# A change to a kernel

A Trainium2 kernel in raw Bass. Each change is traced through the code before it is run; then its result is given, and at the end why.

## The inputs

The reference program's inputs, by name, type and shape:

~~~text
r_user_features: int32 [512, 1]
r_candidate_features: int32 [512, 1]
r_recent_features: int32 [512, 50]
L0_rec_user_emb: float32 [12500, 128]
L0_rec_cand_emb: float32 [2500, 128]
L0_rec_recent_emb: float32 [50, 2500, 128]
L0_rec_gru_W_ih: float32 [384, 128]
L0_rec_gru_W_hh: float32 [384, 128]
L0_rec_gru_b_ih: float32 [384]
L0_rec_gru_b_hh: float32 [384]
L0_rec_att_W1: float32 [512, 32]
L0_rec_att_b1: float32 [32]
L0_rec_att_a1: float32 []
L0_rec_att_W2: float32 [32, 32]
L0_rec_att_b2: float32 [32]
L0_rec_att_a2: float32 []
L0_rec_att_W3: float32 [32, 1]
L0_rec_att_b3: float32 [1]
L0_rec_aug_Wr: float32 [256, 128]
L0_rec_aug_br: float32 [128]
L0_rec_aug_Wu: float32 [256, 128]
L0_rec_aug_bu: float32 [128]
L0_rec_aug_Wh: float32 [256, 128]
L0_rec_aug_bh: float32 [128]
L0_rec_dnn_W1: float32 [384, 128]
L0_rec_dnn_b1: float32 [128]
L0_rec_bn1_g: float32 [128]
L0_rec_bn1_b: float32 [128]
L0_rec_dnn_a1: float32 []
L0_rec_dnn_W2: float32 [128, 64]
L0_rec_dnn_b2: float32 [64]
L0_rec_bn2_g: float32 [64]
L0_rec_bn2_b: float32 [64]
L0_rec_dnn_a2: float32 []
L0_rec_dnn_W3: float32 [64, 1]
L0_rec_dnn_b3: float32 [1]
~~~

## The kernel

This version passes the check below. Parts that the changes do not touch are left out, as marked.

~~~python
import concourse.bass as bass
from concourse import mybir
from contextlib import ExitStack
B = 512
P = 128
NC = B // P
T = 50
CANDS = 2500
USERS = 12500
H2 = 64
A = 32
G = P // A
LAG = 5
FIRST = LAG + 1
RING = 8
AHEAD = 4
LOOPS = (T - FIRST - AHEAD) // RING
WHOLE = T - LAG
HALVES = (slice(0, B // 2), slice(B // 2, B))
EPS = 1e-5
(IH_R, IH_Z, IH_N, HH_R, HH_Z, HH_N, AUG_R, AUG_U, AUG_H, BN1_G, BN1_B, ATT_B1, ATT_B2,
 BN2_G, BN2_B, ATT_A1, ATT_A2, DNN_A1, DNN_A2, ATT_B3, DNN_B3, SMALL) = range(22)
(W_IR, W_IZ, W_IN, W_HR, W_HZ, W_HN, W_ARX, W_AUX, W_AHX, W_ARH, W_AUH, W_AHH,
 W_DU, W_DC, W_DH, WEIGHTS) = range(16)
SPLIT = W_AHH
INPUT = W_IN + 1
def recommender(nc, recent_idx, user_idx, cand_idx, user_emb, cand_emb, recent_emb,
# ... lines 28 to 31 left out
    ALU = mybir.AluOpType
    ACT = mybir.ActivationFunctionType
    with ExitStack() as ctx:
        def sb(name, shape, dt=fp32):
            return ctx.enter_context(nc.sbuf_tensor(name, shape, dt))
        def sem(name):
            return ctx.enter_context(nc.semaphore(name))
# ... lines 39 to 43 left out
        bias_z = sb("bias_z", [P, 1])
# ... lines 45 to 56 left out
        identity = sb("identity", [P, P])
# ... lines 58 to 66 left out
        fix_idx = sb("fix_idx", [P, 2, NC], i32)
        rows = sb("rows", [P, RING, NC, P])
        fix_rows = sb("fix_rows", [P, 2, NC, P])
        x_hi = sb("x_hi", [P, 2, B], fp32r)
        x_lo = sb("x_lo", [P, 2, B], fp32r)
        user_t = sb("user_t", [P, B])
        cand_t = sb("cand_t", [P, B])
# ... lines 74 to 81 left out
        zh = sb("zh", [P, B])
        zn = sb("zn", [P, B])
        hc = sb("hc", [P, G, B])
# ... lines 85 to 92 left out
        score_all = sb("score_all", [P, 2, G, B])
        score_dram = nc.dram_tensor("score_dram", [G, B], fp32, kind="Internal").ap()
# ... lines 95 to 97 left out
        ar = sb("ar", [P, B])
        au = sb("au", [P, B])
        su = sb("su", [P, B])
        rh = sb("rh", [P, B])
        hhat = sb("hhat", [P, B])
        keep = sb("keep", [P, B])
        take = sb("take", [P, B])
        dy = sb("dy", [P, B])
        dn = sb("dn", [P, B])
        stats = sb("stats", [P, 2, 6])
        aggr = sb("aggr", [P, 2])
        eps = sb("eps", [P, 1])
        pace = sb("pace", [P, 1])
        table_touch = sb("table_touch", [P, 1])
        std = sb("std", [P, 1])
        rstd = sb("rstd", [P, 1])
# ... lines 114 to 119 left out
        def bank(name):
            return ctx.enter_context(nc.psum_tensor(name, [P, B], fp32))
        ps_r, ps_z, ps_nx, ps_nh = bank("ps_r"), bank("ps_z"), bank("ps_nx"), bank("ps_nh")
        ps_x, ps_att, ps_au = bank("ps_x"), bank("ps_att"), bank("ps_au")
        ps_a = bank("ps_a")
# ... lines 125 to 129 left out
        idx_step, idx_ready, idx_copied = map(sem, ("idx_step", "idx_ready", "idx_copied"))
        gathered = [sem(f"gathered{s}") for s in range(RING)]
        fix_gathered = [sem("user_gathered"), sem("cand_gathered")]
        paced = sem("paced")
        aug_zeroed, table_loaded = map(sem, ("aug_zeroed", "table_loaded"))
        setup_step, w_ready, bias_ready, gru_zeroed = map(
            sem, ("setup_step", "w_ready", "bias_ready", "gru_zeroed"))
        fix_turned, fix_copied, cand_done, att_c_ready, att_w_ready = map(
            sem, ("fix_turned", "fix_copied", "cand_done", "att_c_ready", "att_w_ready"))
        x_turned, x_hi_ready, x_lo_ready = map(sem, ("x_turned", "x_hi_ready", "x_lo_ready"))
        nx_done, r_done, nh_done, z_done = map(sem, ("nx_done", "r_done", "nh_done", "z_done"))
        r_ready, z_ready, n_ready = map(sem, ("r_ready", "z_ready", "n_ready"))
        rhn_ready, n_pre_ready, zh_ready, zn_ready = map(sem, ("rhn_ready", "n_pre_ready", "zh_ready", "zn_ready"))
        h_ready, h_hi_ready, h_lo_ready, hc_ready = map(sem, ("h_ready", "h_hi_ready", "h_lo_ready", "hc_ready"))
        att1_done, att2_done, att3_done = map(sem, ("att1_done", "att2_done", "att3_done"))
# ... lines 145 to 147 left out
        spread = [sem(f"spread{j}") for j in range(G)]
        ar_done, au_done, ah_done = map(sem, ("ar_done", "au_done", "ah_done"))
        ar_ready, au_ready, hhat_ready = map(sem, ("ar_ready", "au_ready", "hhat_ready"))
        ah_hi_ready, ah_lo_ready = map(sem, ("ah_hi_ready", "ah_lo_ready"))
        rh_ready, su_ready, keep_ready, take_ready, ah_ready, constants_set = map(
            sem, ("rh_ready", "su_ready", "keep_ready", "take_ready", "ah_ready", "constants_set"))
# ... lines 154 to 156 left out
        def col(c, parts=P):
            return sm[0:parts, c:c + 1]
        def exists(i, k):
            return 0 <= RING * i + k < T if isinstance(i, int) else True
        def count(eng, semaphore, value):
            if not isinstance(value, int) or value > 0:
                eng.wait_ge(semaphore, value)
        def ends_group(i, k):
            return exists(i, k) and (k % G == G - 1 or (isinstance(i, int) and RING * i + k == T - 1))
        def scores_at_once(i, k):
            return ends_group(i, k - 1) and exists(i, k) and not opening(i, k)
        def scores_later(i, k):
            return ends_group(i, k - 2) and not scores_at_once(i, k - 1)
        def group(i, k):
            return (RING // G) * i + k // G
        def opening(i, k):
            return isinstance(i, int) and RING * i + k < LAG
        def pieces(gru):
            if gru:
                return ((slice(0, B), ps_a, ps_a),)
            return (HALVES[0], ps_a, ps_nh), (HALVES[1], ps_z, ps_nx)
        def aug_count(s, piece=1):
            if isinstance(s, int) and s >= WHOLE:
                return WHOLE + 2 * (s - WHOLE) + piece + 1
            return s + 1
        def run(eng, step):
            for k in range(FIRST):
                step(0, k)
            with eng.Fori(0, LOOPS) as i:
                for k in range(FIRST, FIRST + RING):
                    step(i, k)
            for k in range(FIRST, T + LAG - RING * LOOPS):
                step(LOOPS, k)
        LEFT, RIGHT = HALVES
# ... lines 191 to 193 left out
        def _(sp):
            sp.dma_start(idx_raw[:, 0:T, :], recent_idx).then_inc(idx_loaded, 16)
            sp.dma_start(fix_raw[:, 0, :], user_idx).then_inc(fix_idx_loaded, 16)
            sp.dma_start(fix_raw[:, 1, :], cand_idx).then_inc(fix_idx_loaded, 16)
            sp.dma_start(w[:, 0:INPUT, :], weights[:, 0:INPUT, :]).then_inc(input_w_loaded, 16)
            sp.dma_start(w[:, INPUT:SPLIT, :], weights[:, INPUT:SPLIT, :]).then_inc(w_loaded, 16)
            sp.dma_start(sm[:], small).then_inc(small_loaded, 16)
            sp.dma_start(w[:, SPLIT:WEIGHTS, :], weights[:, SPLIT:WEIGHTS, :]).then_inc(rest_w_loaded, 16)
            sp.dma_start(w1[:], att_w1).then_inc(att_loaded, 16)
            sp.dma_start(d2[:], dnn_w2).then_inc(dnn_loaded, 16)
            sp.dma_start(d3[:], dnn_w3).then_inc(dnn_loaded, 16)
            sp.dma_start(bias_rows[:], dnn_bias).then_inc(dnn_loaded, 16)
            sp.wait_ge(diag_cleared, 2)
            for j in range(G):
                block_j = slice(A * j, A * (j + 1))
                sp.dma_start(w2_diag[block_j, block_j], att_w2).then_inc(att_loaded, 16)
                sp.dma_start(w3_diag[block_j, j:j + 1], att_w3).then_inc(att_loaded, 16)
            for g in range(-(-T // G)):
                sp.wait_ge(score_ready, g + 1)
                for j in range(G):
                    count(sp, spread[j], 16 * g)
                sp.dma_start(score_dram, score[:]).then_inc(score_stored, 16)
                sp.wait_ge(score_stored, 16 * g + 16)
                count(sp, su_ready, G * g - G)
                for j in range(min(G, T - G * g)):
                    sp.dma_start(score_all[:, g % 2, j, :], score_dram[j:j + 1, :].broadcast_to([P, B]))\
                        .then_inc(spread[j], 16)
            sp.wait_ge(y_ready, 2)
            sp.dma_start(out, y[:]).then_inc(stored, 16)
            sp.wait_ge(stored, 16)
        @block.gpsimd
        def _(pool):
            nc.gpsimd.iota(idx_off[:], pattern=[[CANDS, T + 2], [0, NC]], base=0,
                           channel_multiplier=0).then_inc(offsets_made, 1)
            nc.gpsimd.memset(identity[:], 0.0).then_inc(identity_step, 1)
            pool.wait_ge(identity_step, 1)
            nc.gpsimd.affine_select(out=identity[:], in_=identity[:], compare_op=ALU.not_equal, fill=1.0,
                                    base=0, pattern=[[-1, P]], channel_multiplier=1).then_inc(identity_step, 1)
            def place_indices(i, k):
                half = (k // AHEAD) % 2
                if not (isinstance(i, int) and RING * i + k < 2 * AHEAD):
                    last = k - AHEAD - 1
                    pool.wait_ge(gathered[last % RING], 16 * NC * (i + last // RING + 1))
                nc.gpsimd.tensor_copy(idx_now[:, half], idx_all[:, bass.ds(RING * i + k, AHEAD), :])\
                    .then_inc(idx_copied, 1)
            def gather(i, k, chunks=range(NC)):
                for c in chunks:
                    nc.gpsimd.indirect_dma_start(
                        rows[:, k % RING, c, :], None, recent_emb,
                        bass.IndirectOffsetOnAxis(ap=idx_now[:, (k // AHEAD) % 2, k % AHEAD, c:c + 1], axis=0))\
                        .then_inc(gathered[k % RING], 16)
            def gather_fixed(f, table):
                for c in range(NC):
                    nc.gpsimd.indirect_dma_start(
                        fix_rows[:, f, c, :], None, table,
                        bass.IndirectOffsetOnAxis(ap=fix_idx[:, f, c:c + 1], axis=0)).then_inc(fix_gathered[f], 16)
            pool.wait_ge(idx_ready, 1)
            place_indices(0, 0)
            pool.wait_ge(idx_copied, 1)
            gather(0, 0)
            pool.wait_ge(idx_ready, 3)
            place_indices(0, AHEAD)
            pool.wait_ge(idx_copied, 2)
            for k in range(1, AHEAD):
                gather(0, k)
            gather_fixed(1, cand_emb)
            def step(i, k):
                t = RING * i + k
                if (k + 1) % AHEAD == 0 and exists(i, k + 1 + AHEAD):
                    place_indices(i, k + 1 + AHEAD)
                    pool.wait_ge(idx_copied, (RING // AHEAD) * i + (k + 1) // AHEAD + 2)
                if exists(i, k + AHEAD):
                    if not opening(i, k):
                        pool.wait_ge(h_ready, t)
                        count(pool, paced, t - LAG)
                        nc.gpsimd.tensor_tensor(pace[:], identity[:, 0:1], identity[:, 0:1], ALU.mult).then_inc(paced, 1)
                    elif k == AHEAD:
                        pool.wait_ge(h_ready, 1)
                    gather(i, k + AHEAD)
                if isinstance(i, int) and t == T - AHEAD:
                    gather_fixed(0, user_emb)
            run(pool, step)
        @block.scalar
        def _(act):
            def split_x(i, k):
                act.wait_ge(x_turned, RING * i + k + 1)
                nc.scalar.activation(x_hi[:, k % 2, :], ps_x[:], ACT.Copy).then_inc(x_hi_ready, 1)
            act.wait_ge(constants_set, 1)
            nc.scalar.activation(table_touch[:], eps[:], ACT.Sigmoid).then_inc(table_loaded, 1)
            act.wait_ge(table_loaded, 1)
            split_x(0, 0)
            act.wait_ge(small_loaded, 16)
            act.wait_ge(bias_ready, 4)
            def make_score(g):
                act.wait_ge(att3_done, g + 1)
                count(act, score_stored, 16 * g)
                nc.scalar.activation(score[:], ps_att[0:G, :], ACT.Sigmoid, bias=col(ATT_B3, G))\
                    .then_inc(score_ready, 1)
            def step(i, k):
                t = RING * i + k
                s = t - LAG
                gru, aug = exists(i, k), exists(i, k - LAG)
                if isinstance(i, int) and t == T:
                    act.wait_ge(fix_turned, 2)
                    nc.scalar.activation(user_t[:], ps_x[:], ACT.Copy).then_inc(fix_copied, 1)
                if not opening(i, k) and exists(i, k + 1):
                    split_x(i, k + 1)
                if gru:
                    act.wait_ge(r_done, t + 1)
                    nc.scalar.activation(r[:], ps_r[:], ACT.Sigmoid, bias=bias_r[:]).then_inc(r_ready, 1)
                    if exists(i, k - 1 - LAG):
                        act.wait_ge(ah_ready, s)
                        nc.scalar.activation(ah_hi[:], ah[:, (k - 1 - LAG) % 2, :], ACT.Copy).then_inc(ah_hi_ready, 1)
                if opening(i, k) and k == G - 1:
                    act.wait_ge(fix_turned, 1)
                    nc.scalar.activation(cand_t[:], ps_att[:], ACT.Copy).then_inc(fix_copied, 1)
                if scores_later(i, k):
                    make_score(group(i, k - 2))
                if gru:
                    act.wait_ge(z_done, t + 1)
                    nc.scalar.activation(z[:], ps_z[:], ACT.Sigmoid, bias=bias_z[:]).then_inc(z_ready, 1)
                if opening(i, k) and k == 0:
                    split_x(0, 1)
                if gru:
                    act.wait_ge(n_pre_ready, t + 1)
                    nc.scalar.activation(n[:], n_pre[:], ACT.Tanh, bias=col(IH_N)).then_inc(n_ready, 1)
                if opening(i, k) and k < LAG - 1:
                    split_x(i, k + 2)
                if aug:
                    for p, (cols, reset, _) in enumerate(pieces(gru)):
                        act.wait_ge(ar_done, aug_count(s, p))
                        nc.scalar.activation(ar[:, cols], reset[:, cols], ACT.Sigmoid, bias=col(AUG_R)).then_inc(ar_ready, 1)
                if aug:
                    act.wait_ge(au_done, s + 1)
                    nc.scalar.activation(au[:], ps_au[:], ACT.Sigmoid, bias=col(AUG_U)).then_inc(au_ready, 1)
                if gru:
                    act.wait_ge(h_ready, t + 1)
                    nc.scalar.activation(h_hi[:, k % RING, :], h[:, k % RING, :], ACT.Copy).then_inc(h_hi_ready, 1)
                if ends_group(i, k - 1):
                    act.wait_ge(att2_done, group(i, k - 1) + 1)
                    nc.scalar.activation(att_p2[:], ps_att[:], ACT.Relu, bias=col(ATT_B2)).then_inc(p2_ready, 1)
                    nc.scalar.activation(att_n2[:], ps_att[:], ACT.Relu, bias=att_nb2[:], scale=-1.0).then_inc(n2_ready, 1)
                if aug:
                    for p, (cols, _, candidate) in enumerate(pieces(gru)):
                        act.wait_ge(ah_done, aug_count(s, p))
                        nc.scalar.activation(hhat[:, cols], candidate[:, cols], ACT.Tanh, bias=col(AUG_H))\
                            .then_inc(hhat_ready, 1)
                if scores_at_once(i, k):
                    make_score(group(i, k - 1))
# ... lines 343 to 354 left out
        def _(dve):
# ... lines 356 to 362 left out
            def idx_op(ins):
                nonlocal steps
                steps += 1
                ins.then_inc(idx_step, 1)
                dve.wait_ge(idx_step, steps)
# ... lines 368 to 391 left out
            def split_x(i, k):
                dve.wait_ge(x_hi_ready, RING * i + k + 1)
                nc.vector.tensor_tensor(x_lo[:, k % 2, :], ps_x[:], x_hi[:, k % 2, :].bitcast(fp32),
                                        ALU.subtract).then_inc(x_lo_ready, 1)
# ... lines 396 to 405 left out
            split_x(0, 0)
            def product(i, k):
                dve.wait_ge(h_ready, RING * i + k + 1)
                nc.vector.tensor_tensor(hc[:, k % G, :], h[:, k % RING, :], cand_t[:], ALU.mult).then_inc(hc_ready, 1)
            def scale_rest():
                dve.wait_ge(dnn_loaded, 48)
                for f, a in enumerate((DNN_A1, DNN_A2)):
                    last = nc.vector.tensor_scalar(rest[:, f:f + 1], col(a), -1.0, 1.0, ALU.mult, ALU.add)
                last.then_inc(rest_made, 1)
                dve.wait_ge(rest_made, 1)
                nc.vector.tensor_scalar(d2_rest[:], d2[:], rest[:, 0:1], None, ALU.mult)
                nc.vector.tensor_scalar(d3_rest[:], d3[:], rest[0:H2, 1:2], None, ALU.mult).then_inc(rest_made, 1)
            def step(i, k):
# ... lines 419 to 421 left out
                slot = k % RING
                if isinstance(i, int) and t == T + 1:
                    scale_rest()
                if not opening(i, k) and exists(i, k + 1):
                    split_x(i, k + 1)
                if gru:
                    dve.wait_ge(nh_done, t + 1)
# ... lines 429 to 436 left out
                    dve.wait_ge(rhn_ready, t + 1)
                    nc.vector.tensor_tensor(n_pre[:], ps_nx[:], rhn[:], ALU.add).then_inc(n_pre_ready, 1)
                if opening(i, k) and k == 0:
                    split_x(0, 1)
                if gru:
                    dve.wait_ge(z_ready, t + 1)
                    nc.vector.tensor_tensor(zh[:], z[:], h[:, (k - 1) % RING, :], ALU.mult).then_inc(zh_ready, 1)
                    if opening(i, k) and k == G - 1:
                        dve.wait_ge(fix_copied, 1)
                        product(i, 0)
# ... lines 447 to 456 left out
                                                   op0=ALU.max, op1=ALU.add).then_inc(o1_ready, 1)
                if gru:
                    dve.wait_ge(n_ready, t + 1)
                    nc.vector.scalar_tensor_tensor(out=zn[:], in0=z[:], scalar=1.0, in1=n[:],
                                                   op0=ALU.subtract, op1=ALU.mult).then_inc(zn_ready, 1)
                if aug:
                    old = ah[:, (k - LAG - 1) % 2, :]
                    for p, (cols, _, _) in enumerate(pieces(gru)):
                        dve.wait_ge(ar_ready, aug_count(s, p))
                        count(dve, ah_ready, aug_count(s - 1))
                        nc.vector.tensor_tensor(rh[:, cols], ar[:, cols], old[:, cols], ALU.mult).then_inc(rh_ready, 1)
                if gru:
                    dve.wait_ge(zh_ready, t + 1)
                    dve.wait_ge(zn_ready, t + 1)
                    nc.vector.tensor_tensor(h[:, slot, :], zh[:], zn[:], ALU.subtract).then_inc(h_ready, 1)
                if gru and not opening(i, k):
                    if k % G == 0:
                        dve.wait_ge(att1_done, group(i, k))
                    product(i, k)
                if opening(i, k) and k < LAG - 1:
                    split_x(i, k + 2)
                if gru:
                    dve.wait_ge(h_ready, t + 1)
                    dve.wait_ge(h_hi_ready, t + 1)
                    nc.vector.tensor_tensor(h_lo[:, slot, :], h[:, slot, :], h_hi[:, slot, :].bitcast(fp32),
# ... lines 482 to 487 left out
                if ends_group(i, k - 1):
                    dve.wait_ge(p2_ready, g + 1)
                    dve.wait_ge(n2_ready, g + 1)
                    nc.vector.scalar_tensor_tensor(out=att_o2[:], in0=att_n2[:], scalar=att_na2[:], in1=att_p2[:],
                                                   op0=ALU.mult, op1=ALU.add).then_inc(o2_ready, 1)
                if aug:
                    new = ah[:, (k - LAG) % 2, :]
                    dve.wait_ge(spread[(k - LAG) % G], 16 * group(i, k - LAG) + 16)
                    dve.wait_ge(au_ready, s + 1)
                    nc.vector.tensor_tensor(su[:], au[:], score_all[:, ((k - LAG) // G) % 2, (k - LAG) % G, :],
                                            ALU.mult).then_inc(su_ready, 1)
                    for p, (cols, _, _) in enumerate(pieces(gru)):
                        dve.wait_ge(su_ready, s + 1)
                        nc.vector.scalar_tensor_tensor(out=keep[:, cols], in0=su[:, cols], scalar=1.0, in1=old[:, cols],
                                                       op0=ALU.subtract, op1=ALU.mult).then_inc(keep_ready, 1)
                    for p, (cols, _, _) in enumerate(pieces(gru)):
                        dve.wait_ge(hhat_ready, aug_count(s, p))
                        nc.vector.tensor_tensor(take[:, cols], su[:, cols], hhat[:, cols], ALU.mult).then_inc(take_ready, 1)
                    for p, (cols, _, _) in enumerate(pieces(gru)):
                        dve.wait_ge(keep_ready, aug_count(s, p))
                        dve.wait_ge(take_ready, aug_count(s, p))
                        nc.vector.tensor_tensor(new[:, cols], take[:, cols], keep[:, cols], ALU.subtract).then_inc(ah_ready, 1)
                if opening(i, k) and k >= G - 1:
                    if k % G == 0:
                        dve.wait_ge(att1_done, group(i, k))
                    product(i, k)
            run(dve, step)
# ... lines 515 to 542 left out
        def _(pe):
            mm = nc.tensor.matmul
            def turn(src, ps, semaphore):
                for c in range(NC):
                    last = nc.tensor.transpose(ps[:, c * P:(c + 1) * P], src[:, c, :], identity[:])
                last.then_inc(semaphore, 1)
            def turn_x(i, k):
                pe.wait_ge(gathered[k % RING], 16 * NC * (i + k // RING + 1))
                turn(rows[:, k % RING], ps_x, x_turned)
            def exact(ps, block_, hi, lo, start, stop, cols=slice(0, B)):
                mm(ps[:, cols], w_hi[:, block_, :], hi[:, cols], start=start, stop=False)
                mm(ps[:, cols], w_lo[:, block_, :], hi[:, cols], start=False, stop=False)
                return mm(ps[:, cols], w_hi[:, block_, :], lo[:, cols], start=False, stop=stop)
            def input_gate(i, k, ps, block_, read, closed):
                pe.wait_ge(x_lo_ready, RING * i + k + 1)
                count(pe, read, RING * i + k)
                return exact(ps, block_, x_hi[:, k % 2, :], x_lo[:, k % 2, :], True, closed)
# ... lines 560 to 566 left out
            pe.wait_ge(w_ready, 2)
            pe.wait_ge(x_lo_ready, 1)
            exact(ps_r, W_IR, x_hi[:, 0, :], x_lo[:, 0, :], False, True).then_inc(r_done, 1)
            exact(ps_z, W_IZ, x_hi[:, 0, :], x_lo[:, 0, :], False, True).then_inc(z_done, 1)
            exact(ps_nx, W_IN, x_hi[:, 0, :], x_lo[:, 0, :], True, True).then_inc(nx_done, 1)
            mm(ps_au[:], w[:, W_HN, :], h[:, RING - 1, :], start=True, stop=True)
            turn_x(0, 1)
            for _ in range(2):
                mm(ps_au[:], w[:, W_HN, :], h[:, RING - 1, :], start=True, stop=True)
            pe.wait_ge(att_w_ready, 1)
            pe.wait_ge(rest_w_loaded, 16)
            pe.wait_ge(aug_zeroed, 3)
            def attention_1(i, k):
                states = [(k - k % G + j) % RING for j in range(G)]
                tiles = [ps_att[A * j:A * (j + 1), :] for j in range(G)]
                count(pe, score_ready, group(i, k))
                pe.wait_ge(hc_ready, RING * i + k + 1)
                for tile, state in zip(tiles, states):
                    mm(tile, w1_hs[:], h[:, state, :], start=True, stop=False)
                for j, tile in enumerate(tiles):
                    last = mm(tile, w1[:, 3, :], hc[:, j, :], start=False, stop=True)
                last.then_inc(att1_done, 1)
            def attention_2(i, k):
                pe.wait_ge(o1_ready, group(i, k) + 1)
                mm(ps_att[:], w2_diag[:], att_o1[:], start=True, stop=True).then_inc(att2_done, 1)
            def attention_3(i, k):
                pe.wait_ge(o2_ready, group(i, k) + 1)
                mm(ps_att[0:G, :], w3_diag[:], att_o2[:], start=True, stop=True).then_inc(att3_done, 1)
# ... lines 595 to 618 left out
            def steady_step(i, k):
# ... lines 620 to 628 left out
                pe.wait_ge(rhn_ready, t)
                exact(ps_nh, W_HN, hi, lo, True, True).then_inc(nh_done, 1)
                if scores_later(i, k):
                    attention_3(i, k - 2)
                exact(ps_z, W_HZ, hi, lo, False, True).then_inc(z_done, 1)
                input_gate(i, k, ps_nx, W_IN, n_pre_ready, True).then_inc(nx_done, 1)
                if ends_group(i, k - 1):
                    attention_1(i, k - 1)
                count(pe, hhat_ready, s)
                exact(ps_a, W_ARX, state_hi, state_lo, True, False)
                count(pe, ah_hi_ready, s)
                mm(ps_a[:], w_hi[:, W_ARH, :], ah_hi[:], start=False, stop=False)
                mm(ps_a[:], w_lo[:, W_ARH, :], ah_hi[:], start=False, stop=False)
                count(pe, ah_lo_ready, s)
                mm(ps_a[:], w_hi[:, W_ARH, :], ah_lo[:], start=False, stop=True).then_inc(ar_done, 1)
                count(pe, au_ready, s)
                exact(ps_au, W_AUX, state_hi, state_lo, True, False)
                exact(ps_au, W_AUH, ah_hi[:], ah_lo[:], False, True).then_inc(au_done, 1)
                if ends_group(i, k - 1):
                    attention_2(i, k - 1)
                if exists(i, k + 1):
                    input_gate(i, k + 1, ps_r, W_IR, r_ready, False)
                pe.wait_ge(ar_ready, s + 1)
                exact(ps_a, W_AHX, state_hi, state_lo, True, False)
                pe.wait_ge(rh_ready, s + 1)
                mm(ps_a[:], w[:, W_AHH, :], rh[:], start=False, stop=True).then_inc(ah_done, 1)
                if exists(i, k + 1):
                    input_gate(i, k + 1, ps_z, W_IZ, z_ready, False)
                if exists(i, k + 2):
                    pe.wait_ge(x_lo_ready, t + 2)
                    turn_x(i, k + 2)
                if scores_at_once(i, k):
                    attention_3(i, k - 1)
            def closing_step(i, k):
                t = RING * i + k
                s = t - LAG
                halves = pieces(False)
                old = ah[:, (k - LAG - 1) % 2, :]
                state_hi, state_lo = h_hi[:, (k - LAG) % RING, :], h_lo[:, (k - LAG) % RING, :]
                if t == T:
                    pe.wait_ge(fix_gathered[0], 16 * NC)
                    turn(fix_rows[:, 0], ps_x, fix_turned)
                if t == T + 1:
                    pe.wait_ge(fix_copied, 2)
                    pe.wait_ge(dnn_loaded, 48)
                    pe.wait_ge(constants_set, 2)
                    for cols, ps in ((LEFT, ps_r), (RIGHT, ps_x)):
                        mm(ps[:, cols], bias_rows[:, 0:P], ones[:, cols], start=True, stop=False)
                        mm(ps[:, cols], w[:, W_DU, :], user_t[:, cols], start=False, stop=False)
                        mm(ps[:, cols], w[:, W_DC, :], cand_t[:, cols], start=False, stop=False)
                pe.wait_ge(au_ready, s)
                exact(ps_au, W_AUX, state_hi, state_lo, True, False)
                if scores_later(i, k):
                    attention_3(i, k - 2)
                pe.wait_ge(hhat_ready, WHOLE)
                pe.wait_ge(ar_ready, aug_count(s - 1))
                for cols, reset, _ in halves:
                    exact(reset, W_ARX, state_hi, state_lo, True, False, cols)
                if ends_group(i, k - 1):
# ... lines 688 to 701 left out
            def step(i, k):
                if opening(i, k):
                    opening_step(i, k)
                elif exists(i, k):
                    steady_step(i, k)
                else:
                    closing_step(i, k)
            run(pe, step)
            def keep_warm(times):
                for _ in range(times):
                    mm(ps_nh[:, LEFT], w[:, W_DH, :], cand_t[:, LEFT], start=True, stop=True)
# ... lines 713 to 735 left out
def kernel(**inputs):
# ... lines 737 to 740 left out
    def rows_of(a, n):
        return a.reshape(n, P, a.shape[1]).transpose(1, 0, 2)
    def chunks(idx):
        return np.ascontiguousarray(idx.reshape(NC, P, -1).transpose(1, 2, 0))
# ... lines 745 to 754 left out
    for c, a in ((IH_R, x["gru_b_ih"][0:P]), (IH_Z, x["gru_b_ih"][P:2 * P]), (IH_N, x["gru_b_ih"][2 * P:]),
# ... lines 756 to 758 left out
                 (ATT_B1, np.tile(x["att_b1"], G)), (ATT_B2, np.tile(x["att_b2"], G)),
# ... lines 760 to 782 left out
    aps = {name: nc.dram_tensor(name, a.shape, mybir.dt.from_np(a.dtype), kind="ExternalInput").ap()
           for name, a in arrays.items()}
    out = nc.dram_tensor("out", (1, B), mybir.dt.float32, kind="ExternalOutput").ap()
# ... lines 786 to 789 left out
~~~

## The check

Each version is built for the chip and then run in the instruction-level simulator with its race detector on. The run must end, and the outputs must be finite and agree with the reference within bounds. A version can fail by a data race, a semaphore race, a deadlock, NaN or inf, wrong values, a read of memory that it has not written, or a refusal by the build. The simulator fills memory that was never written with NaN and refuses most reads of bytes that still belong to an earlier tile.

## Change 1, to the kernel above

~~~diff
--- before.py
+++ after.py
@@ -16,6 +16,9 @@
 AHEAD = 4
 LOOPS = (T - FIRST - AHEAD) // RING
 WHOLE = T - LAG
+TURNED = LAG + 3
+SLOTS = 4
+SQUARE = 32
 HALVES = (slice(0, B // 2), slice(B // 2, B))
 EPS = 1e-5
 (IH_R, IH_Z, IH_N, HH_R, HH_Z, HH_N, AUG_R, AUG_U, AUG_H, BN1_G, BN1_B, ATT_B1, ATT_B2,
@@ -67,6 +70,9 @@
         fix_idx = sb("fix_idx", [P, 2, NC], i32)
         rows = sb("rows", [P, RING, NC, P])
         fix_rows = sb("fix_rows", [P, 2, NC, P])
+        x_dram = nc.dram_tensor("x_dram", [SLOTS, B, P], fp32, kind="Internal").ap()
+        x_square = sb("x_square", [P, SLOTS, B])
+        x_t = sb("x_t", [P, 2, B])
         x_hi = sb("x_hi", [P, 2, B], fp32r)
         x_lo = sb("x_lo", [P, 2, B], fp32r)
         user_t = sb("user_t", [P, B])
@@ -107,7 +113,6 @@
         stats = sb("stats", [P, 2, 6])
         aggr = sb("aggr", [P, 2])
         eps = sb("eps", [P, 1])
-        pace = sb("pace", [P, 1])
         table_touch = sb("table_touch", [P, 1])
         std = sb("std", [P, 1])
         rstd = sb("rstd", [P, 1])
@@ -130,7 +135,8 @@
         idx_step, idx_ready, idx_copied = map(sem, ("idx_step", "idx_ready", "idx_copied"))
         gathered = [sem(f"gathered{s}") for s in range(RING)]
         fix_gathered = [sem("user_gathered"), sem("cand_gathered")]
-        paced = sem("paced")
+        x_stored = sem("x_stored")
+        x_squared = [sem(f"x_squared{j}") for j in range(SLOTS)]
         aug_zeroed, table_loaded = map(sem, ("aug_zeroed", "table_loaded"))
         setup_step, w_ready, bias_ready, gru_zeroed = map(
             sem, ("setup_step", "w_ready", "bias_ready", "gru_zeroed"))
@@ -171,6 +177,12 @@
             return (RING // G) * i + k // G
         def opening(i, k):
             return isinstance(i, int) and RING * i + k < LAG
+        def starts_group(i, k):
+            return k % G == 0
+        def by_pe(i, k):
+            return isinstance(i, int) and RING * i + k < TURNED
+        def homed(i, k):
+            return exists(i, k) and not (isinstance(i, int) and RING * i + k == T - 1)
         def pieces(gru):
             if gru:
                 return ((slice(0, B), ps_a, ps_a),)
@@ -208,7 +220,7 @@
                 block_j = slice(A * j, A * (j + 1))
                 sp.dma_start(w2_diag[block_j, block_j], att_w2).then_inc(att_loaded, 16)
                 sp.dma_start(w3_diag[block_j, j:j + 1], att_w3).then_inc(att_loaded, 16)
-            for g in range(-(-T // G)):
+            def spread_scores(g):
                 sp.wait_ge(score_ready, g + 1)
                 for j in range(G):
                     count(sp, spread[j], 16 * g)
@@ -218,6 +230,22 @@
                 for j in range(min(G, T - G * g)):
                     sp.dma_start(score_all[:, g % 2, j, :], score_dram[j:j + 1, :].broadcast_to([P, B]))\
                         .then_inc(spread[j], 16)
+            def square_x(t):
+                slot = t % SLOTS
+                sp.wait_ge(gathered[t % RING], 16 * NC * (t // RING + 1))
+                if t >= TURNED + SLOTS:
+                    sp.wait_ge(x_turned, t - SLOTS + 1)
+                sp.dma_start(x_dram[slot].rearrange("(c p) d -> p c d", p=P), rows[:, t % RING]).then_inc(x_stored, 16)
+                sp.wait_ge(x_stored, 16 * (t - TURNED + 1))
+                source = x_dram[slot].rearrange("(c b) (i d) -> i b c d", b=SQUARE, d=SQUARE)
+                for j in range(P // SQUARE):
+                    sp.dma_start(x_square[SQUARE * j:SQUARE * (j + 1), slot, :].rearrange("b (c d) -> b c d", d=SQUARE),
+                                 source[j]).then_inc(x_squared[slot], 16)
+            for t in range(TURNED - AHEAD, T + LAG):
+                if t % G == 0:
+                    spread_scores(t // G - 1)
+                if TURNED <= t + AHEAD < T:
+                    square_x(t + AHEAD)
             sp.wait_ge(y_ready, 2)
             sp.dma_start(out, y[:]).then_inc(stored, 16)
             sp.wait_ge(stored, 16)
@@ -257,27 +285,43 @@
             for k in range(1, AHEAD):
                 gather(0, k)
             gather_fixed(1, cand_emb)
+            def split_x(i, k):
+                pool.wait_ge(x_hi_ready, RING * i + k + 1)
+                nc.gpsimd.tensor_tensor(x_lo[:, k % 2, :], x_t[:, k % 2, :], x_hi[:, k % 2, :].bitcast(fp32),
+                                        ALU.subtract).then_inc(x_lo_ready, 1)
+            def product(i, k):
+                if k % G == 0:
+                    pool.wait_ge(att1_done, group(i, k))
+                pool.wait_ge(h_lo_ready, RING * i + k + 1)
+                nc.gpsimd.tensor_tensor(hc[:, k % G, :], h[:, k % RING, :], cand_t[:], ALU.mult).then_inc(hc_ready, 1)
             def step(i, k):
                 t = RING * i + k
+                if exists(i, k + AHEAD):
+                    if opening(i, k) and k == AHEAD:
+                        pool.wait_ge(h_ready, 1)
+                    elif isinstance(i, int) and t == LAG:
+                        pool.wait_ge(h_ready, AHEAD)
+                    gather(i, k + AHEAD, range(0, 2))
                 if (k + 1) % AHEAD == 0 and exists(i, k + 1 + AHEAD):
                     place_indices(i, k + 1 + AHEAD)
                     pool.wait_ge(idx_copied, (RING // AHEAD) * i + (k + 1) // AHEAD + 2)
+                if exists(i, k - 1) and not opening(i, k - 1):
+                    product(i, k - 1)
                 if exists(i, k + AHEAD):
-                    if not opening(i, k):
-                        pool.wait_ge(h_ready, t)
-                        count(pool, paced, t - LAG)
-                        nc.gpsimd.tensor_tensor(pace[:], identity[:, 0:1], identity[:, 0:1], ALU.mult).then_inc(paced, 1)
-                    elif k == AHEAD:
-                        pool.wait_ge(h_ready, 1)
-                    gather(i, k + AHEAD)
+                    gather(i, k + AHEAD, range(2, 3))
+                if exists(i, k + 1) and not by_pe(i, k + 1):
+                    split_x(i, k + 1)
+                if exists(i, k + AHEAD):
+                    gather(i, k + AHEAD, range(3, NC))
                 if isinstance(i, int) and t == T - AHEAD:
                     gather_fixed(0, user_emb)
             run(pool, step)
         @block.scalar
         def _(act):
             def split_x(i, k):
+                source = ps_x[:] if by_pe(i, k) else x_t[:, k % 2, :]
                 act.wait_ge(x_turned, RING * i + k + 1)
-                nc.scalar.activation(x_hi[:, k % 2, :], ps_x[:], ACT.Copy).then_inc(x_hi_ready, 1)
+                nc.scalar.activation(x_hi[:, k % 2, :], source, ACT.Copy).then_inc(x_hi_ready, 1)
             act.wait_ge(constants_set, 1)
             nc.scalar.activation(table_touch[:], eps[:], ACT.Sigmoid).then_inc(table_loaded, 1)
             act.wait_ge(table_loaded, 1)
@@ -296,14 +340,14 @@
                 if isinstance(i, int) and t == T:
                     act.wait_ge(fix_turned, 2)
                     nc.scalar.activation(user_t[:], ps_x[:], ACT.Copy).then_inc(fix_copied, 1)
-                if not opening(i, k) and exists(i, k + 1):
-                    split_x(i, k + 1)
                 if gru:
                     act.wait_ge(r_done, t + 1)
                     nc.scalar.activation(r[:], ps_r[:], ACT.Sigmoid, bias=bias_r[:]).then_inc(r_ready, 1)
                     if exists(i, k - 1 - LAG):
                         act.wait_ge(ah_ready, s)
                         nc.scalar.activation(ah_hi[:], ah[:, (k - 1 - LAG) % 2, :], ACT.Copy).then_inc(ah_hi_ready, 1)
+                if not opening(i, k) and exists(i, k + 1):
+                    split_x(i, k + 1)
                 if opening(i, k) and k == G - 1:
                     act.wait_ge(fix_turned, 1)
                     nc.scalar.activation(cand_t[:], ps_att[:], ACT.Copy).then_inc(fix_copied, 1)
@@ -311,7 +355,8 @@
                     make_score(group(i, k - 2))
                 if gru:
                     act.wait_ge(z_done, t + 1)
-                    nc.scalar.activation(z[:], ps_z[:], ACT.Sigmoid, bias=bias_z[:]).then_inc(z_ready, 1)
+                    gate = z if opening(i, k) else ps_z
+                    nc.scalar.activation(gate[:], ps_z[:], ACT.Sigmoid, bias=bias_z[:]).then_inc(z_ready, 1)
                 if opening(i, k) and k == 0:
                     split_x(0, 1)
                 if gru:
@@ -322,10 +367,12 @@
                 if aug:
                     for p, (cols, reset, _) in enumerate(pieces(gru)):
                         act.wait_ge(ar_done, aug_count(s, p))
-                        nc.scalar.activation(ar[:, cols], reset[:, cols], ACT.Sigmoid, bias=col(AUG_R)).then_inc(ar_ready, 1)
+                        gate = reset if gru else ar
+                        nc.scalar.activation(gate[:, cols], reset[:, cols], ACT.Sigmoid, bias=col(AUG_R)).then_inc(ar_ready, 1)
                 if aug:
                     act.wait_ge(au_done, s + 1)
-                    nc.scalar.activation(au[:], ps_au[:], ACT.Sigmoid, bias=col(AUG_U)).then_inc(au_ready, 1)
+                    gate = ps_au if homed(i, k) else au
+                    nc.scalar.activation(gate[:], ps_au[:], ACT.Sigmoid, bias=col(AUG_U)).then_inc(au_ready, 1)
                 if gru:
                     act.wait_ge(h_ready, t + 1)
                     nc.scalar.activation(h_hi[:, k % RING, :], h[:, k % RING, :], ACT.Copy).then_inc(h_hi_ready, 1)
@@ -336,7 +383,7 @@
                 if aug:
                     for p, (cols, _, candidate) in enumerate(pieces(gru)):
                         act.wait_ge(ah_done, aug_count(s, p))
-                        nc.scalar.activation(hhat[:, cols], candidate[:, cols], ACT.Tanh, bias=col(AUG_H))\
+                        nc.scalar.activation(hhat[:, cols], (ps_x if gru else candidate)[:, cols], ACT.Tanh, bias=col(AUG_H))\
                             .then_inc(hhat_ready, 1)
                 if scores_at_once(i, k):
                     make_score(group(i, k - 1))
@@ -407,6 +454,16 @@
             def product(i, k):
                 dve.wait_ge(h_ready, RING * i + k + 1)
                 nc.vector.tensor_tensor(hc[:, k % G, :], h[:, k % RING, :], cand_t[:], ALU.mult).then_inc(hc_ready, 1)
+            def turn_x(i, k):
+                dve.wait_ge(x_squared[k % SLOTS], 16 * (P // SQUARE) * ((RING // SLOTS) * i + k // SLOTS
+                                                                       - (TURNED + SLOTS - 1 - k % SLOTS) // SLOTS + 1))
+                nc.vector.transpose(x_t[:, k % 2, :], x_square[:, k % SLOTS, :]).then_inc(x_turned, 1)
+            def scale(i, k):
+                gate, scaled = (ps_au, ps_au) if homed(i, k) else (au, su)
+                dve.wait_ge(spread[(k - LAG) % G], 16 * group(i, k - LAG) + 16)
+                dve.wait_ge(au_ready, RING * i + k - LAG + 1)
+                nc.vector.tensor_tensor(scaled[:], gate[:], score_all[:, ((k - LAG) // G) % 2, (k - LAG) % G, :],
+                                        ALU.mult).then_inc(su_ready, 1)
             def scale_rest():
                 dve.wait_ge(dnn_loaded, 48)
                 for f, a in enumerate((DNN_A1, DNN_A2)):
@@ -422,7 +479,7 @@
                 slot = k % RING
                 if isinstance(i, int) and t == T + 1:
                     scale_rest()
-                if not opening(i, k) and exists(i, k + 1):
+                if not opening(i, k) and exists(i, k + 1) and by_pe(i, k + 1):
                     split_x(i, k + 1)
                 if gru:
                     dve.wait_ge(nh_done, t + 1)
@@ -440,7 +497,8 @@
                     split_x(0, 1)
                 if gru:
                     dve.wait_ge(z_ready, t + 1)
-                    nc.vector.tensor_tensor(zh[:], z[:], h[:, (k - 1) % RING, :], ALU.mult).then_inc(zh_ready, 1)
+                    gate = z if opening(i, k) else ps_z
+                    nc.vector.tensor_tensor(zh[:], gate[:], h[:, (k - 1) % RING, :], ALU.mult).then_inc(zh_ready, 1)
                     if opening(i, k) and k == G - 1:
                         dve.wait_ge(fix_copied, 1)
                         product(i, 0)
@@ -457,22 +515,24 @@
                                                    op0=ALU.max, op1=ALU.add).then_inc(o1_ready, 1)
                 if gru:
                     dve.wait_ge(n_ready, t + 1)
-                    nc.vector.scalar_tensor_tensor(out=zn[:], in0=z[:], scalar=1.0, in1=n[:],
+                    gate, share = (z, zn) if opening(i, k) else (ps_z, ps_z)
+                    if not opening(i, k):
+                        dve.wait_ge(zh_ready, t + 1)
+                    nc.vector.scalar_tensor_tensor(out=share[:], in0=gate[:], scalar=1.0, in1=n[:],
                                                    op0=ALU.subtract, op1=ALU.mult).then_inc(zn_ready, 1)
                 if aug:
                     old = ah[:, (k - LAG - 1) % 2, :]
                     for p, (cols, _, _) in enumerate(pieces(gru)):
                         dve.wait_ge(ar_ready, aug_count(s, p))
                         count(dve, ah_ready, aug_count(s - 1))
-                        nc.vector.tensor_tensor(rh[:, cols], ar[:, cols], old[:, cols], ALU.mult).then_inc(rh_ready, 1)
+                        gate = ps_a if gru else ar
+                        nc.vector.tensor_tensor(rh[:, cols], gate[:, cols], old[:, cols], ALU.mult).then_inc(rh_ready, 1)
                 if gru:
                     dve.wait_ge(zh_ready, t + 1)
                     dve.wait_ge(zn_ready, t + 1)
-                    nc.vector.tensor_tensor(h[:, slot, :], zh[:], zn[:], ALU.subtract).then_inc(h_ready, 1)
-                if gru and not opening(i, k):
-                    if k % G == 0:
-                        dve.wait_ge(att1_done, group(i, k))
-                    product(i, k)
+                    nc.vector.tensor_tensor(h[:, slot, :], zh[:], share[:], ALU.subtract).then_inc(h_ready, 1)
+                if gru and aug and not starts_group(i, k - LAG):
+                    scale(i, k)
                 if opening(i, k) and k < LAG - 1:
                     split_x(i, k + 2)
                 if gru:
@@ -492,21 +552,23 @@
                                                    op0=ALU.mult, op1=ALU.add).then_inc(o2_ready, 1)
                 if aug:
                     new = ah[:, (k - LAG) % 2, :]
-                    dve.wait_ge(spread[(k - LAG) % G], 16 * group(i, k - LAG) + 16)
-                    dve.wait_ge(au_ready, s + 1)
-                    nc.vector.tensor_tensor(su[:], au[:], score_all[:, ((k - LAG) // G) % 2, (k - LAG) % G, :],
-                                            ALU.mult).then_inc(su_ready, 1)
+                    if not gru or starts_group(i, k - LAG):
+                        scale(i, k)
+                    scaled, taken = (ps_au, ps_au) if homed(i, k) else (su, take)
                     for p, (cols, _, _) in enumerate(pieces(gru)):
                         dve.wait_ge(su_ready, s + 1)
-                        nc.vector.scalar_tensor_tensor(out=keep[:, cols], in0=su[:, cols], scalar=1.0, in1=old[:, cols],
+                        nc.vector.scalar_tensor_tensor(out=keep[:, cols], in0=scaled[:, cols], scalar=1.0, in1=old[:, cols],
                                                        op0=ALU.subtract, op1=ALU.mult).then_inc(keep_ready, 1)
+                    if exists(i, k + 2) and not by_pe(i, k + 2):
+                        turn_x(i, k + 2)
                     for p, (cols, _, _) in enumerate(pieces(gru)):
                         dve.wait_ge(hhat_ready, aug_count(s, p))
-                        nc.vector.tensor_tensor(take[:, cols], su[:, cols], hhat[:, cols], ALU.mult).then_inc(take_ready, 1)
+                        dve.wait_ge(keep_ready, aug_count(s, p))
+                        nc.vector.tensor_tensor(taken[:, cols], scaled[:, cols], hhat[:, cols], ALU.mult).then_inc(take_ready, 1)
                     for p, (cols, _, _) in enumerate(pieces(gru)):
                         dve.wait_ge(keep_ready, aug_count(s, p))
                         dve.wait_ge(take_ready, aug_count(s, p))
-                        nc.vector.tensor_tensor(new[:, cols], take[:, cols], keep[:, cols], ALU.subtract).then_inc(ah_ready, 1)
+                        nc.vector.tensor_tensor(new[:, cols], taken[:, cols], keep[:, cols], ALU.subtract).then_inc(ah_ready, 1)
                 if opening(i, k) and k >= G - 1:
                     if k % G == 0:
                         dve.wait_ge(att1_done, group(i, k))
@@ -569,10 +631,7 @@
             exact(ps_r, W_IR, x_hi[:, 0, :], x_lo[:, 0, :], False, True).then_inc(r_done, 1)
             exact(ps_z, W_IZ, x_hi[:, 0, :], x_lo[:, 0, :], False, True).then_inc(z_done, 1)
             exact(ps_nx, W_IN, x_hi[:, 0, :], x_lo[:, 0, :], True, True).then_inc(nx_done, 1)
-            mm(ps_au[:], w[:, W_HN, :], h[:, RING - 1, :], start=True, stop=True)
             turn_x(0, 1)
-            for _ in range(2):
-                mm(ps_au[:], w[:, W_HN, :], h[:, RING - 1, :], start=True, stop=True)
             pe.wait_ge(att_w_ready, 1)
             pe.wait_ge(rest_w_loaded, 16)
             pe.wait_ge(aug_zeroed, 3)
@@ -630,32 +689,33 @@
                 exact(ps_nh, W_HN, hi, lo, True, True).then_inc(nh_done, 1)
                 if scores_later(i, k):
                     attention_3(i, k - 2)
+                input_gate(i, k, ps_nx, W_IN, n_pre_ready, True).then_inc(nx_done, 1)
                 exact(ps_z, W_HZ, hi, lo, False, True).then_inc(z_done, 1)
-                input_gate(i, k, ps_nx, W_IN, n_pre_ready, True).then_inc(nx_done, 1)
                 if ends_group(i, k - 1):
                     attention_1(i, k - 1)
-                count(pe, hhat_ready, s)
+                count(pe, rh_ready, s)
                 exact(ps_a, W_ARX, state_hi, state_lo, True, False)
                 count(pe, ah_hi_ready, s)
                 mm(ps_a[:], w_hi[:, W_ARH, :], ah_hi[:], start=False, stop=False)
                 mm(ps_a[:], w_lo[:, W_ARH, :], ah_hi[:], start=False, stop=False)
                 count(pe, ah_lo_ready, s)
                 mm(ps_a[:], w_hi[:, W_ARH, :], ah_lo[:], start=False, stop=True).then_inc(ar_done, 1)
-                count(pe, au_ready, s)
+                count(pe, ah_ready, s)
                 exact(ps_au, W_AUX, state_hi, state_lo, True, False)
                 exact(ps_au, W_AUH, ah_hi[:], ah_lo[:], False, True).then_inc(au_done, 1)
                 if ends_group(i, k - 1):
                     attention_2(i, k - 1)
                 if exists(i, k + 1):
                     input_gate(i, k + 1, ps_r, W_IR, r_ready, False)
-                pe.wait_ge(ar_ready, s + 1)
-                exact(ps_a, W_AHX, state_hi, state_lo, True, False)
+                count(pe, hhat_ready, s)
+                exact(ps_x, W_AHX, state_hi, state_lo, True, False)
                 pe.wait_ge(rh_ready, s + 1)
-                mm(ps_a[:], w[:, W_AHH, :], rh[:], start=False, stop=True).then_inc(ah_done, 1)
+                mm(ps_x[:], w[:, W_AHH, :], rh[:], start=False, stop=True).then_inc(ah_done, 1)
                 if exists(i, k + 1):
+                    pe.wait_ge(h_ready, t + 1)
                     input_gate(i, k + 1, ps_z, W_IZ, z_ready, False)
-                if exists(i, k + 2):
-                    pe.wait_ge(x_lo_ready, t + 2)
+                if by_pe(i, k + 2):
+                    pe.wait_ge(hhat_ready, s + 1)
                     turn_x(i, k + 2)
                 if scores_at_once(i, k):
                     attention_3(i, k - 1)
@@ -665,9 +725,6 @@
                 halves = pieces(False)
                 old = ah[:, (k - LAG - 1) % 2, :]
                 state_hi, state_lo = h_hi[:, (k - LAG) % RING, :], h_lo[:, (k - LAG) % RING, :]
-                if t == T:
-                    pe.wait_ge(fix_gathered[0], 16 * NC)
-                    turn(fix_rows[:, 0], ps_x, fix_turned)
                 if t == T + 1:
                     pe.wait_ge(fix_copied, 2)
                     pe.wait_ge(dnn_loaded, 48)
@@ -681,6 +738,11 @@
                 if scores_later(i, k):
                     attention_3(i, k - 2)
                 pe.wait_ge(hhat_ready, WHOLE)
+                if t == T:
+                    pe.wait_ge(fix_gathered[0], 16 * NC)
+                    turn(fix_rows[:, 0], ps_x, fix_turned)
+                    pe.wait_ge(h_ready, T)
+                    pe.wait_ge(rh_ready, WHOLE)
                 pe.wait_ge(ar_ready, aug_count(s - 1))
                 for cols, reset, _ in halves:
                     exact(reset, W_ARX, state_hi, state_lo, True, False, cols)
~~~

### Trace

1. The diff in order.
   - Constants: `TURNED = LAG + 3` = 8, `SLOTS` 4, `SQUARE` 32.
   - Buffers: `x_dram`, `x_square` (8 KiB per partition) and `x_t` (4 KiB) arrive; `pace` goes.
   - Semaphores: `x_stored` and `x_squared[4]` arrive; `paced` goes.
   - Helpers: `starts_group`, `by_pe`, `homed`.
   - SP: `spread_scores` is interleaved with the new `square_x`.
   - Pool: `split_x` and `product` arrive, and the gathers are split by chunk.
   - ACT: `split_x` picks `ps_x` or `x_t` and moves after r. Gates are written in place in `ps_z`, `ps_a`, `ps_au`; `hhat` reads `ps_x`.
   - DVE: `turn_x` and `scale` arrive; `split_x` is guarded by `by_pe`; in-place operands are used; the steady products leave.
   - PE: warm-up matmuls go, nx moves before z, AHX goes to `ps_x`, `turn_x` is guarded by `by_pe`, and the closing turn moves.

2. Layout of the new transpose. `x_dram[slot]` receives row c*128+p from `rows[p, c]`. `source[j]` has shape 32 x 16 x 32 and its destination view is also 32 x 16 x 32, so `x_square[32j+b, 32c+d]` holds x[32c+b, 32j+d]. The Trainium skill's VectorE page says the transpose works in 32x32 blocks, giving `x_t[32j+d, 32c+b]` = x[32c+b, 32j+d]. That is feature by batch, the same as PE produced.

3. Counts on SP. `x_stored` is waited at 16*(t-7) after each single store, so t=8 waits 16 and t=49 waits 672, with one store in flight. `x_squared[slot]` gains 64 per step. In `turn_x`, t=8 gives 2-(11//4)+1 = 1, so 64; t=11 gives 2-2+1 = 1; t=12 gives 3-2+1 = 2, so 128. Reuse of a slot at t=12 waits `x_turned` 9, which means x(8) was turned and its four loads had landed. Both `x_dram` and `x_square` reuse are covered.

4. SP order. The loop runs t=4 to 54: `spread_scores(0)` at t=4, then squares 8 to 11, `spread_scores(1)` at t=8, and finally group 12 at t=52. Can SP stall the rest? Score 0 is made at step 5 and x(8) is first wanted by DVE at step 6. Score 1 comes at the end of step 8 and x(12) is wanted at step 10. No cycle shows.

5. DVE operands. Each new form has one PSUM input: `ps_z` with the previous `h` or with `n`, `zh` with `ps_z`, `ps_a` with `old`, `ps_au` with `score_all`, `old` or `hhat`, and `ps_au` with `keep`. The PSUM writes are fp32. Pool's `split_x` and `product` touch only SBUF. The at-most-one-PSUM-input rule for VectorE and the no-PSUM rule for GpSimd are kept.

6. In-place banks. `ps_z`: zn waits `zh_ready` before overwriting, and PE's next z gate waits `h_ready` t+1 as well as `z_ready`. `ps_a`: PE waits `rh_ready` s. `ps_au`: PE waits `ah_ready` s, after take and new. `ps_x` at step 5: AHX comes after `input_gate(6, ps_r)`, which waits `x_lo_ready` 7, so x(6) has been read. Each reuse has its wait.

7. Who turns x(7), and who reads it? `run` calls `step(0, k)` for k = 0..5 with integer i, then enters `Fori` with k = 6..13. `by_pe` begins `return isinstance(i, int) and RING * i + k < TURNED`. The `exists` helper has the same test to separate loop values, so inside the loop `by_pe` is False for every k.
   - Step 5 (i=0) on PE: `if by_pe(i, k + 2)` is 7 < 8, True. `turn_x(0, 7)` writes `ps_x` and raises `x_turned` to 8.
   - Step 5 on DVE: `if exists(i, k + 2) and not by_pe(i, k + 2)` is False, so nothing goes to `x_t` for x(7).
   - Step 6, first loop trip, on ACT: `split_x(i, 7)` evaluates `by_pe(i, 7)` as False, so `source` is `x_t[:, 1, :]`.
   - Step 6 on Pool: `not by_pe(i, 7)` is True, so Pool's `split_x` also reads `x_t[:, 1, :]`.
   - Step 6 on DVE: its own `split_x` from `ps_x` is skipped.

8. Does anything fill `x_t[:, 1, :]` before that read? The printed writer is DVE `turn_x`, writing slot k % 2. Its first call is at step 6 for k+2 = 8, slot 0. Slot 1 is first written at step 7 for k = 9. SP's `square_x` starts at t = 8, so x(7) is never put in `x_square` either. Nor does the wait stop ACT: it wants `x_turned` >= 8, and PE's turn at step 5 supplies that eighth increment. ACT therefore copies 512 columns never written, and Pool subtracts from the same bytes. Could `i` be an integer in the loop? A loop value that were an int would make the same `exists` distinction pointless, and a single traced body serves trips at different t, so it cannot be.

9. Consequences. `x_hi[:, 1]` and `x_lo[:, 1]` for x(7) carry the NaN fill, and PE's `input_gate(7, ps_r)` multiplies it in. The state h(7) and everything after would be NaN. PE's correct turn of x(7) in `ps_x` has no reader, and step 6's AHX overwrites it.

10. Remaining places. `x_turned` passes from PE to DVE: DVE at step 6 has waited `nh_done` 7, which PE issues after its turn of x(7), and MATMULs complete in program order by the TensorE page, so the increments are ordered. `hc_ready` passes from DVE (states 0 to 4) to Pool at state 5, behind `h_lo_ready` 6. Rows reuse at step 8 (slot 4) follows Pool's wait on `x_hi_ready` 9. In the closing step, the `ps_x` turn waits `hhat_ready` 45, and `ps_z` and `ps_a` are covered by `h_ready` 50 and `rh_ready` 45. The whole SBUF total cannot be formed from the printed lines; growth is about 12 KiB. Parts of `closing_step`, `opening_step`, `steady_step` and `step` are left out, but the finding rests on printed lines.

11. Weighing. The one fault found is certain on every schedule: the handover falls at x(8), while the code can tell PE-turned states only in the unrolled steps, whose last one covers x(6) as k+1. The read at step 6 of unwritten `x_t[:, 1, :]` is met before any output. It could be reported as NaN on the way, but the root event is the read of never-written memory. The forecast is a failure there, with NaN as the next most likely label.

Verdict before the run: it reads memory that it has not written, or goes out of bounds (chance of passing: 4 in 100).

### Result

The version read memory that it had not written, or went out of bounds.

~~~text
RuntimeError: Attempt to read data for sbuf tensor x_t (id: 38) accessed memory that's uninitialized
~~~

## Trying a fix

Steps 7 and 8 already found this: the unwritten data in `x_t` is slot 1, read for x(7) at step 6. `TURNED = LAG + 3` sets the fault off; 7 puts the change of turner at the last state which `by_pe` can recognise.

~~~diff
--- before.py
+++ after.py
@@ -17,5 +17,5 @@
 LOOPS = (T - FIRST - AHEAD) // RING
 WHOLE = T - LAG
-TURNED = LAG + 3
+TURNED = LAG + 2
 SLOTS = 4
 SQUARE = 32
~~~

At step 5 DVE turns x(7) into slot 1 of `x_t`, and step 6 reads it there. SP squares x(7) at t=3, before `spread_scores(0)`. `turn_x` then counts 64 for x(7) to x(10) and 128 for x(11), and slot 3 is refilled after `x_turned` 8. No buffer grows. PE's last opening turn is likely x(6), on left-out lines. The main risk is a race or wait that the first fault hid. Chance of passing: 82 in 100.

The patched version passed the check.

The pass confirms in the simulator that the read of unwritten `x_t` is gone; it was not run on a chip. This cures the fault and adds no order beyond the handover at x(7). Only PE's turn of x(7) is given up. The cause's "the last state which `by_pe` can recognise" holds for readers alone, and for them that state is x(6): the writers' tests in step 5 already reach x(7) as `k + 2`. `steady_step`'s guarded `turn_x` is now dead and could go.

## Why change 1 failed

The code decides the case: a state turned by PE must have every later test of `by_pe` made in an unrolled step. The helper answers False inside `Fori`, and `FIRST = LAG + 1` makes step 5 the last one unrolled before the loop, whose readers go no further than x(6).

Before the change every x came through `ps_x`, so the boundary did not matter. By the code a chip would be harmed: x(7) would be replaced by whatever bytes lie in that slot (not run).

The trace in hindsight. Step 7 decided it, by evaluating `by_pe` with a loop value at step 6; step 8 completed it by showing that slot 1 has no writer before x(9) while `x_turned` already reaches 8.

The message bears out step 8's inference that `i` is not an integer inside `Fori`, and settles step 11's doubt: the read is reported, before any NaN. Step 9's spread of NaN to later states was not run.

The pass of the patched version supports, in the simulator only, the closures of steps 2, 5 and 6. In steps 3, 4 and 10 it supports them with the handover moved one state earlier: SP's loop starts at t=3, and DVE's turn of x(7) at step 5 follows its own split of x(6), which PE turned. Step 10 noted partly left-out functions; the choice of `x_t` and the missing writer need none of their hidden lines. That `x_turned` reaches 8 also counts PE's opening turns, which are partly left out; the message bears it out, since the read was reached.

To carry over. When a change switches producers at a fixed step through a test that is False for loop values, check that every test which picks the writer or a reader of the old producer's last item is made in the unrolled steps, including calls for k + 1 and k + 2.
